# A change to a kernel

A Trainium2 kernel in raw Bass. Each change is traced through the code before it is run; then its result is given, and at the end why.

## The inputs

From the reference program:

~~~python
kernel_name = 'mk_lm_tower_d1_tok_ids1024_r4_bb5fb0'
~~~

The reference program's inputs, by name, type and shape:

~~~text
x: int32 [8, 512]
L0_tok_level_emb: float32 [32, 256]
L0_attn_w_attn: float32 [256, 768]
L0_attn_w_proj: float32 [256, 256]
L0_ffn_w1: float32 [1024, 256]
L0_ffn_conv_w: float32 [1024, 1, 3]
L0_ffn_conv_b: float32 [1024]
L0_ffn_w2: float32 [256, 1024]
~~~

## The kernel

This version passes the check below. Parts that the changes do not touch are left out, as marked.

~~~python
from contextlib import ExitStack
import concourse.bass as bass
from concourse import mybir
ALU = mybir.AluOpType
ACT = mybir.ActivationFunctionType
AX_X = mybir.AxisListType.X
F32 = mybir.dt.float32
BF16 = mybir.dt.bfloat16
F16 = mybir.dt.float16
I32 = mybir.dt.int32
P = 128
B, T = 8, 512
D = 256
H, HD = 16, 16
L = 32
HID = 1024
TT = T // P
DC = D // P
HC = HID // P
QH = P // L
SC = H // QH
SIDE = (1, 2, 3)
EMB_SCALE = 0.15
LN_EPS = 1e-5
QMAX = 127.0
CLIP = 1e-5
ROUND = 12582912.0
LIFT = 256.0
FAR = -(2.0 ** 100)
FINITE = 3.0e38
OPEN = (40.0, 91.0, 123.0)
CLOSE = (41.0, 93.0, 125.0)
KB = len(OPEN + CLOSE) * B
C_ID, C_LEV, C_HEAD8, C_HEAD4, C_SUB1, C_SUB2 = 0, P, P + 1, P + 9, P + 13, P + 14
C_TOKEN, C_SIGN = P + 15, P + 16
C_ALL = P + 24
# ... lines 37 to 54 left out
def stages(i):
    return {k: not isinstance(i, int) or 0 <= i + k < B for k in range(-1, 4)}
def wait(eng, sem, value):
    if isinstance(value, int) and value <= 0:
        return
    eng.wait_ge(sem, value)
def at(t, b, *rest):
    if isinstance(b, int):
        return t[(slice(None), b) + rest]
    v = t[(slice(None), bass.ds(b, 1)) + rest]
    return v.rearrange("p o a -> p (o a)" if len(v.shape) == 3 else "p o a b -> p (o a) b")
def build(nc, x, level_emb, w_attn, w_proj, w1, conv_w, conv_b, w2, cf, ck, out):
    with ExitStack() as ctx:
        def sb(name, shape, dt):
            return ctx.enter_context(nc.sbuf_tensor(name, shape, dt))
        def sem(name):
            return ctx.enter_context(nc.semaphore(name))
        bank = [ctx.enter_context(nc.psum_tensor(f"bank{n}", [P, 512], F32)) for n in range(8)]
# ... lines 73 to 93 left out
        cws = sb("cws", [P, HC, 3], F32)
        cb = sb("cb", [P, HC], F32)
# ... lines 96 to 134 left out
        hid = sb("hid", [P, 2, HC, T], F32)
        expo = [hid[:, r, 0:SC, :] for r in range(2)]
        w1_raw = hid[:, 0, SC:HC, :].rearrange("p c t -> p (c t)")
        w2_raw = hid[:, 1, SC:HC, :].rearrange("p c t -> p (c t)")
        hid_q = [y_norm[:, :, :, :].rearrange("p r t d -> p (r t d)").bitcast(F16).rearrange("p (c t) -> p c t", t=T),
                 sb("hid_q", [P, HC, T], F16)[:, :, :]]
        o_copy = sb("o_copy", [P, TT, D], F32)
        side = sb("side", [P, len(SIDE), T], F32)
        top = sb("top", [P, T], F32)
        ht = sb("ht", [P, 2, 5, TT], F32)
        hscale = sb("hscale", [P, T], F32)
        names = """rows_gate finish_gate o_copied top_scaled last_out last_scaled quantise_gate is_token step_psum w_rounded side_ready side_added low_ready exp_seen lev_side x_in ident_ready emb_in cf_in ck_in wa_in wp_in w1_in w2_in conv_in out_done
            set_up emb_done emb_stat emb_xhat xhat_tp xhat_ready qk_psum q_ready k_ready k_sb v_psum v_ready s_psum s_parts
            s_split tab_ready tab_copied emb_split lev_chain levels_ready wabs wsum_psum wscaled wq_chain wq_ready
# ... lines 149 to 158 left out
        def _(sp):
# ... lines 160 to 168 left out
            sp.dma_start(cw[:, :, :], conv_w).then_inc(s["conv_in"], 16)
            sp.dma_start(cb[:, :], conv_b).then_inc(s["conv_in"], 16)
            with sp.Fori(0, B - 1, 1) as b:
                sp.wait_ge(s["out_ready"], b + 1)
# ... lines 173 to 180 left out
        def _(pe):
# ... lines 182 to 210 left out
            def spread_levels(b):
                wait(pe, s["row_max_ready"], TT * b)
                pick = ident_bf[:, b:b + 1] if isinstance(b, int) else ident_bf[:, bass.ds(b, 1)]
                nc.tensor.matmul(bank[0][:, :], pick.broadcast_to([P, P]), level_rows[:, :],
                                 start=True, stop=True).then_inc(s["level_psum"], 1)
            def score_rows(b, t):
                if t == 0:
                    pe.wait_ge(s["absent_ready"], b + 1)
                else:
                    wait(pe, s["row_max_ready"], TT * b + t - 1)
                nc.tensor.matmul(bank[(t + 1) % 2][:, :], at(onehot, b, slice(t * P, (t + 1) * P)), tab_rows[:, :],
                                 start=True, stop=True).then_inc(s["score_rows"], 1)
            def turn_max(b):
                pe.wait_ge(s["neg_lo_ready"], b + 1)
                wait(pe, s["exp_ready"], SC * b)
                view = bank[2][:, 0:T // 2].bitcast(BF16)
                for t in range(TT):
                    mm = nc.tensor.transpose(view[0:2 * H, t * P:(t + 1) * P],
                                             neg_max[:, t, :, :].rearrange("p a h -> p (a h)"), ident_bf[:, :])
                mm.then_inc(s["neg_psum"], 1)
            def score_cols(b, c):
                if c == 0:
                    pe.wait_ge(s["neg_ready"], b + 1)
                elif c >= 2:
                    pe.wait_ge(s["exp_ready"], SC * b + c - 1)
                o = bank[2 + (c + 1) % 2][:, :]
                nc.tensor.matmul(o, tab_rows[:, c * P:(c + 1) * P], at(onehot, b, slice(None)), start=True, stop=False)
                nc.tensor.matmul(o, head_rows[:, c * P:(c + 1) * P], neg_t[:, :],
                                 start=False, stop=True).then_inc(s["score_cols"], 1)
            def gather_values(b, r, t):
                if t == 0:
                    pe.wait_ge(s["weighted"], 2 * b + 2)
                    wait(pe, s["yt_ready"], 2 * b - 1)
                elif t == 1:
                    wait(pe, s["yt_ready"], 2 * b)
                else:
                    pe.wait_ge(s["y_ready"], TT * b + t - 1)
                w = QH * HD + QH
                for c in range(SC):
                    mm = nc.tensor.matmul(bank[4 + t % 2][:, c * w:(c + 1) * w], expo[r][:, c, t * P:(t + 1) * P],
                                          v_blk[:, c, :], start=True, stop=True)
                mm.then_inc(s["y_psum"], 1)
            def turn_y(b, r, u):
                pe.wait_ge(s["y_ready"], TT * b + 3 + u)
                for t in range(2):
                    for j in range(DC):
                        n = (t * DC + j) * P
                        mm = nc.tensor.transpose(bank[4 + u][:, n:n + P], y_norm[:, r, 2 * u + t, j * P:(j + 1) * P],
                                                 ident)
                mm.then_inc(s["yt_psum"], 1)
            def project(b, u):
                pe.wait_ge(s["yt_ready"], 2 * b + u + 1)
                wait(pe, s["xt_ready"], 2 * (b - 2) + u + 1)
                for t in range(2):
                    n = (2 * u + t) * P
                    o = bank[6 + u][:, t * D:(t + 1) * D]
                    nc.tensor.matmul(o, at(onehot, b, slice(n, n + P)), emb_tab[:, :], start=True, stop=False)
                    for j in range(DC):
                        mm = nc.tensor.matmul(o, y_t[:, u, t, j, :], wp[:, j, :], start=False, stop=(j == DC - 1))
                mm.then_inc(s["h1_psum"], 1)
            def turn_x(b, u):
                if u == 0:
                    pe.wait_ge(s["x_lo_ready"], b + 1)
                last = 2 * (b + 1) + u + 1
                wait(pe, s["h1_ready"], last if not isinstance(b, int) else min(last, 2 * B))
                view = bank[6 + u][:, :].bitcast(F16)
                for t in range(2):
                    for k in range(2 * DC):
                        part = (x_hi, x_lo)[k // DC]
                        n = (t * 2 * DC + k) * P
                        j = k % DC
                        mm = nc.tensor.transpose(view[:, n:n + P], part[:, 2 * u + t, j * P:(j + 1) * P],
                                                 ident_h[:, :])
                mm.then_inc(s["xt_psum"], 1)
            def attend(i, par):
                live = stages(i)
                if live[3]:
                    spread_levels(i + 3)
                for half in range(2):
                    for t in (2 * half, 2 * half + 1):
                        if live[1]:
                            gather_values(i + 1, 1 - par, t)
                    for c in (2 * half, 2 * half + 1):
                        if live[2]:
                            score_cols(i + 2, c)
                if live[3]:
                    score_rows(i + 3, 0)
                    score_rows(i + 3, 1)
                if live[1]:
                    turn_y(i + 1, 1 - par, 0)
                    turn_y(i + 1, 1 - par, 1)
                if live[-1]:
                    turn_x(i - 1, 0)
                    turn_x(i - 1, 1)
                for u in range(2):
                    if live[3]:
                        score_rows(i + 3, 2 + u)
                    if live[1]:
                        project(i + 1, u)
                if live[3]:
                    turn_max(i + 3)
# ... lines 312 to 329 left out
            def expand(b, c):
                if c == 0:
                    pe.wait_ge(s["xt_ready"], 2 * b + 2)
                wait(pe, s["tap_right"], HC * b + c - 3)
                for j in range(DC):
                    for a in range(2):
                        mm = nc.tensor.matmul(bank[c % 4][:, :], w1t[:, j, c * P:(c + 1) * P],
                                              xs_t[:, a * DC + j, bass.ds(b, 1), :].rearrange("p o t -> p (o t)")
                                              if not isinstance(b, int) else xs_t[:, a * DC + j, b, :],
                                              start=(j == 0 and a == 0), stop=(j == DC - 1 and a == 1))
                mm.then_inc(s["p_psum"], 1)
            def turn_top(b):
                pe.wait_ge(s["top_ready"], b + 1)
                wait(pe, s["top_col"], b)
                for t in range(TT):
                    mm = nc.tensor.transpose(bank[4][:, t * P:(t + 1) * P], top[:, t * P:(t + 1) * P], ident)
                mm.then_inc(s["top_psum"], 1)
            def spread_scale(b, r):
                pe.wait_ge(s["hs_chain"], 4 * b + 4)
                wait(pe, s["hs_ready"], b)
                for t in range(TT):
                    mm = nc.tensor.matmul(bank[5][:, t * P:(t + 1) * P],
                                          ht[:, r, 3, t:t + 1].broadcast_to([P, P]), ident, start=True, stop=True)
                mm.then_inc(s["hs_psum"], 1)
            def contract(b, b_par, t):
                if t == 0:
                    pe.wait_ge(s["hid_rounded"], 4 * b + 4)
                    wait(pe, s["o_copied"], TT * b)
                o = bank[6 + t // 2][:, (t % 2) * D:(t % 2 + 1) * D]
                for c in range(HC):
                    mm = nc.tensor.matmul(o, hid_q[b_par][:, c, t * P:(t + 1) * P], w2t[:, c, :],
                                          start=(c == 0), stop=(c == HC - 1))
                mm.then_inc(s["o_psum"], 1)
            def contract_last():
                for q in range(HC // 2):
                    pe.wait_ge(s["hid_rounded"], 4 * (B - 1) + q + 1)
                    if q == 0:
                        pe.wait_ge(s["o_copied"], TT * (B - 1))
                    for t in range(TT):
                        for c in (2 * q, 2 * q + 1):
                            mm = nc.tensor.matmul(bank[(6, 7, 0, 1)[t]][:, 0:D],
                                                  hid_q[(B - 1) % 2][:, c, t * P:(t + 1) * P], w2t[:, c, :],
                                                  start=(c == 0), stop=(c == HC - 1))
                        if q == HC // 2 - 1:
                            mm.then_inc(s["o_psum"], 1)
            def feed(i, par, rows_left=False):
                live = stages(i)
                for c in range(4):
                    if live[2]:
                        expand(i + 2, c)
                if live[1]:
                    turn_top(i + 1)
                    spread_scale(i + 1, 1 - par)
                for q in (2, 3):
                    for c in (2 * q, 2 * q + 1):
                        if live[2]:
                            expand(i + 2, c)
                    if rows_left:
                        turn_x(B - 1, q - 2)
                    else:
                        contract(i, par, 2 * q - 4)
                        contract(i, par, 2 * q - 3)
                if rows_left:
                    pe.wait_ge(s["xt_ready"], 2 * B)
                    for t in range(TT):
                        contract(i, par, t)
            for half in range(2):
                for t in (2 * half, 2 * half + 1):
                    gather_values(B - 2, 0, t)
                for c in (2 * half, 2 * half + 1):
                    score_cols(B - 1, c)
            for u in range(2):
                turn_y(B - 2, 0, u)
            for u in range(2):
                turn_x(B - 4, u)
            pe.wait_ge(s["wq_ready"], 2)
            pe.wait_ge(s["exp_ready"], SC * B)
            pe.wait_ge(s["row_max_ready"], TT * B)
# ... lines 408 to 417 left out
            for u in range(2):
                turn_x(B - 3, u)
            expand(0, 6)
            expand(0, 7)
            for u in range(2):
                project(B - 1, u)
            for c in range(4):
                expand(1, c)
            for u in range(2):
                turn_x(B - 2, u)
            pe.wait_ge(s["yt_ready"], 2 * B)
            turn_top(0)
            spread_scale(0, 0)
            for c in range(4, HC):
                expand(1, c)
            feed(0, 0, rows_left=True)
            with pe.Fori(1, B - 4, 2) as i:
                for k in range(2):
                    feed(i + k, 1 - k)
            feed(B - 3, 1)
            feed(B - 2, 0)
            contract_last()
        @block.scalar
        def _(act):
# ... lines 442 to 456 left out
            def put_max(b):
                act.wait_ge(s["neg_psum"], b + 1)
                nc.scalar.activation(neg_t[:, :], bank[2][0:2 * H, 0:T // 2].bitcast(BF16),
                                     ACT.Copy).then_inc(s["neg_ready"], 1)
            def exponent(b, r, c):
                act.wait_ge(s["score_cols"], SC * b + c + 1)
                nc.scalar.activation(expo[r][:, c, :], bank[2 + (c + 1) % 2][:, :], ACT.Exp).then_inc(s["exp_ready"], 1)
            def put_yt(b, u):
                act.wait_ge(s["yt_psum"], 2 * b + u + 1)
                nc.scalar.activation(y_t[:, u, :, :, :].rearrange("p t c k -> p (t c k)"), bank[4 + u][:, :],
                                     ACT.Copy).then_inc(s["yt_ready"], 1)
            def put_h1(b, u):
                act.wait_ge(s["h1_psum"], 2 * b + u + 1)
                nc.scalar.activation(at(h1, b, slice(2 * u, 2 * u + 2), slice(None)),
                                     bank[6 + u][:, :].rearrange("p (t d) -> p t d", d=D), ACT.Copy).then_inc(s["h1_ready"], 1)
            def layer_norm(b, t):
                if t == 0:
                    act.wait_ge(s["rstd_ready"], 2 * b + 2)
                    act.sem_inc(s["rows_gate"], 1)
                nc.scalar.activation(xn[:, t, :], at(h1, b, t, slice(None)), ACT.Identity, bias=st[:, 6, t:t + 1],
                                     scale=st[:, 5, t:t + 1]).then_inc(s["xn_ready"], 1)
            def round_up(b, t):
                act.wait_ge(s["qs_chain"], 4 * b + 4)
                wait(act, s["x_hi_ready"], TT * b)
                nc.scalar.activation(xr[:, t, :], xn[:, t, :], ACT.Identity, bias=round_col[:, :],
                                     scale=st[:, 11, t:t + 1]).then_inc(s["xr_ready"], 1)
            def put_xt(b, u):
                act.wait_ge(s["xt_psum"], 2 * b + u + 1)
                lo, hi = 2 * u * P, (2 * u + 2) * P
                dst = (xs_t[:, :, b, lo:hi] if isinstance(b, int)
                       else xs_t[:, :, bass.ds(b, 1), lo:hi].rearrange("p k o t -> p k (o t)"))
                nc.scalar.activation(dst.rearrange("p k (t m) -> p t k m", m=P),
                                     bank[6 + u][:, :].bitcast(F16).rearrange("p (t k m) -> p t k m", t=2, k=2 * DC),
                                     ACT.Copy).then_inc(s["xt_ready"], 1)
            def attend(i, par):
                live = stages(i)
                if live[2]:
                    exponent(i + 2, par, 0)
                    exponent(i + 2, par, 1)
                for t in range(TT):
                    if live[0]:
                        layer_norm(i, t)
                if live[2]:
                    exponent(i + 2, par, 2)
                    exponent(i + 2, par, 3)
                for u in range(2):
                    if live[1]:
                        put_yt(i + 1, u)
                for u in range(2):
                    if live[-1]:
                        put_xt(i - 1, u)
                for t in range(TT):
                    if live[0]:
                        round_up(i, t)
                for u in range(2):
                    if live[1]:
                        put_h1(i + 1, u)
                if live[3]:
                    put_max(i + 3)
            def round_weights(n, v):
                act.wait_ge(s["wscaled"], 2)
                nc.scalar.activation(v, v, ACT.Identity, bias=round_col[:, :],
                                     scale=winv[:, n:n + 1]).then_inc(s["w_rounded"], 1)
# ... lines 520 to 532 left out
            def left_tap(b, r, c):
                act.wait_ge(s["p_psum"], HC * b + c + 1)
                if c == SIDE[0]:
                    wait(act, s["side_added"], len(SIDE) * b)
                nc.scalar.activation(side[:, SIDE.index(c), 1:T], bank[c % 4][:, 0:T - 1], ACT.Copy,
                                     scale=cws[:, c, 0:1]).then_inc(s["side_ready"], 1)
            def middle_tap(b, r, c):
                act.wait_ge(s["p_psum"], HC * b + c + 1)
                if c % 2 == 0:
                    wait(act, s["hid_rounded"], 4 * (b - 2) + c // 2 + 1)
                nc.scalar.activation(hid[:, r, c, :], bank[c % 4][:, :], ACT.Identity, bias=cb[:, c:c + 1],
                                     scale=cws[:, c, 1:2]).then_inc(s["tap_mid"], 1)
            def put_o(b, r, t):
                act.wait_ge(s["o_psum"], TT * b + 2 * (t // 2) + 2)
                wait(act, s["out_ready"], b)
                nc.scalar.activation(o_copy[:, t, :], bank[6 + t // 2][:, (t % 2) * D:(t % 2 + 1) * D], ACT.Copy,
                                     scale=ht[:, r, 4, t:t + 1]).then_inc(s["o_copied"], 1)
            def taps(b, r, q):
                for c in (2 * q, 2 * q + 1):
                    if c in SIDE:
                        left_tap(b, r, c)
                    middle_tap(b, r, c)
            def silu(b, r, q):
                act.wait_ge(s["tap_right"], HC * b + 2 * q + 2)
                if any(c in SIDE for c in (2 * q, 2 * q + 1)):
                    act.wait_ge(s["side_added"], len(SIDE) * b + sum(c <= 2 * q + 1 for c in SIDE))
                v = hid[:, r, 2 * q:2 * q + 2, :].rearrange("p c t -> p (c t)")
                nc.scalar.activation(v, v, ACT.Silu).then_inc(s["silu_ready"], 1)
            def put_scale(b):
                act.wait_ge(s["hs_psum"], b + 1)
                wait(act, s["scaled"], 4 * b)
                nc.scalar.activation(hscale[:, :], bank[5][:, :], ACT.Copy).then_inc(s["hs_ready"], 1)
            def feed(i, par, rows_left=False):
                live = stages(i)
                if live[2]:
                    taps(i + 2, par, 0)
                    taps(i + 2, par, 1)
                if live[1]:
                    put_scale(i + 1)
                if live[2]:
                    taps(i + 2, par, 2)
                    silu(i + 2, par, 0)
                    taps(i + 2, par, 3)
                    silu(i + 2, par, 2)
                    silu(i + 2, par, 1)
                    silu(i + 2, par, 3)
                if rows_left:
                    put_xt(B - 1, 0)
                    put_xt(B - 1, 1)
                for t in range(TT):
                    put_o(i, par, t)
            exponent(B - 1, 1, 0)
            exponent(B - 1, 1, 1)
            for t in range(TT):
                layer_norm(B - 3, t)
            exponent(B - 1, 1, 2)
            exponent(B - 1, 1, 3)
            for u in range(2):
                put_yt(B - 2, u)
            for u in range(2):
                put_xt(B - 4, u)
            act.wait_ge(s["y_psum"], TT * (B - 1))
            act.wait_ge(s["wq_ready"], 2)
            act.wait_ge(s["conv_ready"], 1)
            taps(0, 0, 0)
            for t in range(TT):
                round_up(B - 3, t)
            taps(0, 0, 1)
            for u in range(2):
                put_h1(B - 2, u)
            for t in range(TT):
                layer_norm(B - 2, t)
            taps(0, 0, 2)
            silu(0, 0, 0)
            for u in range(2):
                put_yt(B - 1, u)
            silu(0, 0, 1)
            for u in range(2):
                put_xt(B - 3, u)
            taps(0, 0, 3)
            for t in range(TT):
                round_up(B - 2, t)
            silu(0, 0, 2)
            for u in range(2):
                put_h1(B - 1, u)
            silu(0, 0, 3)
            taps(1, 1, 0)
            taps(1, 1, 1)
            for t in range(TT):
                layer_norm(B - 1, t)
            for u in range(2):
                put_xt(B - 2, u)
            put_scale(0)
            taps(1, 1, 2)
            silu(1, 1, 0)
            for t in range(TT):
                round_up(B - 1, t)
            taps(1, 1, 3)
            silu(1, 1, 2)
            silu(1, 1, 1)
            silu(1, 1, 3)
            feed(0, 0, rows_left=True)
            with act.Fori(1, B - 4, 2) as i:
                for k in range(2):
                    feed(i + k, 1 - k)
            feed(B - 3, 1)
            feed(B - 2, 0)
        @block.gpsimd
        def _(pool):
            nc.gpsimd.memset(ones[:, :], 1.0).then_inc(s["set_up"], 1)
            nc.gpsimd.memset(minus_half[:, :], -0.5).then_inc(s["set_up"], 1)
            nc.gpsimd.memset(round_col[:, :], ROUND).then_inc(s["set_up"], 1)
            nc.gpsimd.memset(level_rows[:, :], 0.0).then_inc(s["set_up"], 1)
            nc.gpsimd.memset(emb_tab[:, :], 0.0).then_inc(s["set_up"], 1)
            pool.wait_ge(s["set_up"], 5)
            pool.wait_ge(s["emb_stat"], 3)
            nc.gpsimd.tensor_tensor(emv[:, 3:4], emv[:, 2:3], minus_half[:, 0:1], ALU.pow).then_inc(s["emb_stat"], 1)
            def weigh(b, r, q):
                pool.wait_ge(s["exp_ready"], SC * b + 2 * q + 2)
                e = expo[r][:, 2 * q:2 * q + 2, :]
                nc.gpsimd.tensor_tensor(e, e, count[:, r:r + 1, :].broadcast_to([P, 2, T]),
                                        ALU.mult).then_inc(s["weighted"], 1)
            def root(b):
                pool.wait_ge(s["var_ready"], b + 1)
                nc.gpsimd.tensor_tensor(st[:, 5, :], st[:, 4, :], minus_half[:, :], ALU.pow).then_inc(s["rstd_ready"], 1)
                pool.wait_ge(s["rstd_ready"], 2 * b + 1)
                nc.gpsimd.tensor_tensor(st[:, 6, :], st[:, 7, :], st[:, 5, :], ALU.mult).then_inc(s["rstd_ready"], 1)
            def quantise(b):
                pool.wait_ge(s["xr_ready"], TT * b + TT)
                pool.sem_inc(s["quantise_gate"], 1)
                for t in range(TT):
                    nc.gpsimd.tensor_scalar(xq[:, t, :], xr[:, t, :], -ROUND, st[:, 10, t:t + 1],
                                            ALU.add, ALU.mult).then_inc(s["xq_ready"], 1)
                for t in range(TT):
                    nc.gpsimd.tensor_scalar(x_hi[:, t, :], xr[:, t, :], -ROUND, st[:, 10, t:t + 1],
                                            ALU.add, ALU.mult).then_inc(s["x_hi_ready"], 1)
            def low_part(b):
                pool.wait_ge(s["x_hi_ready"], TT * b + TT)
                nc.gpsimd.tensor_tensor(x_lo[:, :, :], xq[:, :, :], x_hi[:, :, :],
                                        ALU.subtract).then_inc(s["x_lo_ready"], 1)
            def attend(i, par):
                live = stages(i)
                if live[-1]:
                    quantise(i - 1)
                if live[0]:
                    root(i)
                if live[2]:
                    weigh(i + 2, par, 0)
                if live[-1]:
                    low_part(i - 1)
                if live[2]:
                    weigh(i + 2, par, 1)
# ... lines 685 to 687 left out
                for k in range(2):
                    attend(i + k, 1 - k)
            def add_side(b, r, c):
                n = len(SIDE) * b + SIDE.index(c) + 1
                pool.wait_ge(s["side_ready"], n)
                pool.wait_ge(s["tap_right"], HC * b + c + 1)
                nc.gpsimd.tensor_tensor(hid[:, r, c, 1:T], hid[:, r, c, 1:T], side[:, SIDE.index(c), 1:T],
                                        ALU.add).then_inc(s["side_added"], 1)
            def scale_hidden(b, r, q):
                pool.wait_ge(s["hs_ready"], b + 1)
                v = hid[:, r, 2 * q:2 * q + 2, :]
                nc.gpsimd.tensor_tensor(v, v, hscale[:, :].unsqueeze(1).broadcast_to([P, 2, T]),
                                        ALU.mult).then_inc(s["scaled"], 1)
            def finish(b):
                pool.wait_ge(s["o_copied"], TT * b + TT)
                pool.sem_inc(s["finish_gate"], 1)
                rows = at(h1, b, slice(None), slice(None))
                nc.gpsimd.tensor_tensor(rows, rows, o_copy[:, :, :], ALU.add).then_inc(s["out_ready"], 1)
            def feed(i, par, rows_left=False):
                live = stages(i)
                add_side(i + 2, par, SIDE[0])
                scale_hidden(i + 1, 1 - par, 0)
                for c in SIDE[1:]:
                    add_side(i + 2, par, c)
                if rows_left:
                    quantise(B - 1)
                    low_part(B - 1)
                for q in range(1, 4):
                    scale_hidden(i + 1, 1 - par, q)
                finish(i)
            attend(B - 3, 1)
            quantise(B - 3)
            root(B - 2)
            low_part(B - 3)
            for c in SIDE:
                add_side(0, 0, c)
            quantise(B - 2)
            root(B - 1)
            low_part(B - 2)
            add_side(1, 1, SIDE[0])
            scale_hidden(0, 0, 0)
            for c in SIDE[1:]:
                add_side(1, 1, c)
            for q in range(1, 4):
                scale_hidden(0, 0, q)
            feed(0, 0, rows_left=True)
            with pool.Fori(1, B - 4, 2) as i:
                for k in range(2):
                    feed(i + k, 1 - k)
            feed(B - 3, 1)
            scale_hidden(B - 1, 1, 2)
            scale_hidden(B - 1, 1, 3)
            finish(B - 2)
        @block.vector
        def _(dve):
            V = nc.vector
            dve.wait_ge(s["cf_in"], 16)
            V.tensor_copy(ident_h[:, :], ident).then_inc(s["ident_ready"], 1)
            V.tensor_copy(ident_bf[:, :], ident).then_inc(s["ident_ready"], 1)
            dve.wait_ge(s["emb_in"], 16)
            V.tensor_scalar(emb[:, :], emb[:, :], EMB_SCALE, None, ALU.mult).then_inc(s["emb_done"], 1)
            dve.wait_ge(s["emb_done"], 1)
            V.bn_stats(est[:, :], emb[:, :]).then_inc(s["emb_stat"], 1)
            dve.wait_ge(s["emb_stat"], 1)
            V.bn_aggr(emv[:, 0:2], est[:, :]).then_inc(s["emb_stat"], 1)
            dve.wait_ge(s["emb_stat"], 2)
            V.tensor_scalar(emv[:, 2:3], emv[:, 1:2], LN_EPS, None, ALU.add).then_inc(s["emb_stat"], 1)
            V.tensor_copy(sign_bf[:, :], sign).then_inc(s["is_token"], 1)
            dve.wait_ge(s["x_in"], 16)
            V.tensor_scalar(is_token[:, :], ids[:, :], token, None, ALU.is_equal).then_inc(s["is_token"], 1)
            dve.wait_ge(s["emb_stat"], 4)
            V.tensor_scalar(xhat[:, :], emb[:, :], emv[:, 0:1], emv[:, 3:4], ALU.subtract,
                            ALU.mult).then_inc(s["emb_xhat"], 1)
            V.memset(y_row, 0.0).then_inc(s["lev_chain"], 1)
            dve.wait_ge(s["step_psum"], 1)
            dve.wait_ge(s["lev_chain"], 1)
            V.tensor_tensor_scan(c_sum, bank[6][0:B, :], y_row, 0.0, ALU.add, ALU.add).then_inc(s["lev_chain"], 1)
            dve.wait_ge(s["lev_chain"], 2)
            V.tensor_scalar(y_low, c_sum, -1.0, None, ALU.mult).then_inc(s["lev_chain"], 1)
            V.tensor_scalar(y_high, c_sum, -1.0, float(L - 1), ALU.mult, ALU.add).then_inc(s["lev_chain"], 1)
            dve.wait_ge(s["lev_chain"], 4)
            V.tensor_tensor_scan(y_row, y_low, y_high, 0.0, ALU.max, ALU.min).then_inc(s["lev_chain"], 1)
            dve.wait_ge(s["set_up"], 5)
            dve.wait_ge(s["lev_chain"], 5)
            V.tensor_tensor(level_rows[0:B, :], y_row, c_sum, ALU.add).then_inc(s["levels_ready"], 1)
            def split(src, dst, n, ready, rows):
                V.tensor_copy(t1[:, 0:n], src).then_inc(ready, 1)
                dve.wait_ge(ready, 1)
                V.scalar_tensor_tensor(r1[:, 0:n], t1[:, 0:n], sub1, src, ALU.mult, ALU.add).then_inc(ready, 1)
                dve.wait_ge(ready, 2)
                V.tensor_copy(t2[:, 0:n], r1[:, 0:n]).then_inc(ready, 1)
                dve.wait_ge(ready, 3)
                V.scalar_tensor_tensor(r2[:, 0:n], t2[:, 0:n], sub2, r1[:, 0:n], ALU.mult, ALU.add).then_inc(ready, 1)
                dve.wait_ge(ready, 4)
                V.tensor_copy(dst, r2[0:rows, 0:n]).then_inc(ready, 1)
                dve.wait_ge(ready, 5)
# ... lines 784 to 797 left out
            def mark_levels(b, r):
                dve.wait_ge(s["level_psum"], b + 1)
                V.tensor_scalar(at(onehot, b, slice(None)), bank[0][:, :], lev_col, None,
                                ALU.is_equal).then_inc(s["onehot_ready"], 1)
                dve.wait_ge(s["onehot_ready"], b + 1)
                V.tensor_tensor_scan(count[:, r, :], at(onehot, b, slice(None)), at(onehot, b, slice(None)), 0.0,
                                     ALU.add, ALU.max).then_inc(s["count_ready"], 1)
                dve.wait_ge(s["count_ready"], b + 1)
                V.tensor_scalar(at(onehot[3 * L:P], b, slice(None)), count[3 * L:P, r, :], 0.0, None,
                                ALU.is_equal).then_inc(s["absent_ready"], 1)
            def find_max(b, t):
                dve.wait_ge(s["score_rows"], TT * b + t + 1)
                V.tensor_reduce(row_max[:, t, :], bank[(t + 1) % 2][:, :].rearrange("p (h l) -> p h l", l=L),
                                AX_X, ALU.max).then_inc(s["row_max_ready"], 1)
            def negate_max(b):
                dve.wait_ge(s["row_max_ready"], TT * b + TT)
                V.tensor_scalar(neg_max[:, :, 0, :], row_max[:, :, :], -1.0, None, ALU.mult).then_inc(s["neg_hi_ready"], 1)
                dve.wait_ge(s["neg_hi_ready"], b + 1)
                V.scalar_tensor_tensor(neg_max[:, :, 1, :], row_max[:, :, :], -1.0, neg_max[:, :, 0, :],
                                       ALU.mult, ALU.subtract).then_inc(s["neg_lo_ready"], 1)
            def normalise(b, r, t):
                w = QH * HD + QH
                view = bank[4 + t % 2][:, 0:SC * w].rearrange("p (c w) -> p c w", w=w)
                dve.wait_ge(s["y_psum"], TT * b + t + 1)
                V.reciprocal(rden[:, t, :].rearrange("p (c j) -> p c j", j=QH),
                             view[:, :, QH * HD:]).then_inc(s["rden_ready"], 1)
                dve.wait_ge(s["rden_ready"], TT * b + t + 1)
                V.tensor_tensor(y_norm[:, r, t, :].rearrange("p (c j d) -> p c j d", j=QH, d=HD),
                                view[:, :, 0:QH * HD].rearrange("p c (j d) -> p c j d", d=HD),
                                rden[:, t, :].rearrange("p (c j) -> p c j", j=QH).unsqueeze(3).broadcast_to([P, SC, QH, HD]),
                                ALU.mult).then_inc(s["y_ready"], 1)
            def h1_tile(b, t):
                return at(h1, b, t, slice(None))
# ... lines 831 to 846 left out
            def find_amax(b):
                dve.wait_ge(s["xn_ready"], TT * b + TT)
                V.tensor_reduce(st[:, 8, :], xn[:, :, :], AX_X, ALU.max, apply_absolute_value=True).then_inc(s["xn_max"], 1)
                dve.wait_ge(s["xn_max"], b + 1)
                V.tensor_scalar(st[:, 9, :], st[:, 8, :], CLIP, None, ALU.max).then_inc(s["qs_chain"], 1)
                dve.wait_ge(s["qs_chain"], 4 * b + 1)
                V.reciprocal(st[:, 8, :], st[:, 9, :]).then_inc(s["qs_chain"], 1)
                V.tensor_scalar(st[:, 10, :], st[:, 9, :], LIFT / QMAX, None, ALU.mult).then_inc(s["qs_chain"], 1)
                dve.wait_ge(s["qs_chain"], 4 * b + 3)
                V.tensor_scalar(st[:, 11, :], st[:, 8, :], QMAX, None, ALU.mult).then_inc(s["qs_chain"], 1)
            def attend(i, par):
                live = stages(i)
                if live[0]:
                    variance(i)
                if live[1]:
                    normalise(i + 1, 1 - par, 0)
                    normalise(i + 1, 1 - par, 1)
                if live[3]:
                    mark_levels(i + 3, 1 - par)
                if live[1]:
                    normalise(i + 1, 1 - par, 2)
                    normalise(i + 1, 1 - par, 3)
                if live[3]:
                    find_max(i + 3, 0)
                    find_max(i + 3, 1)
                if live[0]:
                    find_amax(i)
                if live[3]:
                    find_max(i + 3, 2)
                    find_max(i + 3, 3)
                    negate_max(i + 3)
            attend(-3, 1)
            dve.wait_ge(s["wsum_psum"], 1)
            V.tensor_scalar(wscale[:, :], bank[7][:, 0:2], 1.0 / (D * HID), CLIP, ALU.mult, ALU.max).then_inc(s["wscaled"], 1)
            dve.wait_ge(s["wscaled"], 1)
            V.reciprocal(winv[:, :], wscale[:, :]).then_inc(s["wscaled"], 1)
            dve.wait_ge(s["conv_in"], 32)
            V.tensor_scalar(cws[:, :, :], cw[:, :, :], wscale[:, 0:1], 1.0 / LIFT, ALU.mult, ALU.mult).then_inc(s["conv_ready"], 1)
            split(emb[:, :], emb_tab[0:3 * L, :], D, s["emb_split"], 3 * L)
            attend(-2, 0)
            for n, (v, q) in enumerate(((w1_raw, w1t), (w2_raw, w2t))):
# ... lines 888 to 890 left out
                dve.wait_ge(s["wq_chain"], n + 1)
                V.tensor_scalar(f, f, -1.0, None, ALU.max).then_inc(s["wq_ready"], 1)
            attend(-1, 1)
            attend(0, 0)
# ... lines 895 to 898 left out
            def outer_taps(b, r, q):
                pair = (2 * q, 2 * q + 1)
                left = [c for c in range(HC) if c not in SIDE]
                for c in pair:
                    if c in left:
                        dve.wait_ge(s["tap_mid"], HC * b + c + 1)
                        V.scalar_tensor_tensor(hid[:, r, c, 1:T], bank[c % 4][:, 0:T - 1], cws[:, c, 0:1],
                                               hid[:, r, c, 1:T], ALU.mult, ALU.add).then_inc(s["tap_left"], 1)
                for c in pair:
                    if c in left:
                        dve.wait_ge(s["tap_left"], len(left) * b + left.index(c) + 1)
                    else:
                        dve.wait_ge(s["tap_mid"], HC * b + c + 1)
                    V.scalar_tensor_tensor(hid[:, r, c, 0:T - 1], bank[c % 4][:, 1:T], cws[:, c, 2:3],
                                           hid[:, r, c, 0:T - 1], ALU.mult, ALU.add).then_inc(s["tap_right"], 1)
            def find_top(b, r):
                dve.wait_ge(s["silu_ready"], 4 * b + 4)
                wait(dve, s["top_psum"], b)
                V.tensor_reduce(top[:, :], hid[:, r, :, :].rearrange("p c t -> p t c"), AX_X, ALU.max,
                                apply_absolute_value=True).then_inc(s["top_ready"], 1)
            def hidden_scale(b, r):
                dve.wait_ge(s["top_psum"], b + 1)
                V.tensor_reduce(ht[:, r, 0, :], bank[4][:, :].rearrange("p (t k) -> p t k", k=P), AX_X,
                                ALU.max).then_inc(s["top_col"], 1)
                dve.wait_ge(s["top_col"], b + 1)
                V.tensor_scalar(ht[:, r, 1, :], ht[:, r, 0, :], CLIP, None, ALU.max).then_inc(s["hs_chain"], 1)
                dve.wait_ge(s["hs_chain"], 4 * b + 1)
                wait(dve, s["o_copied"], TT * (b - 1))
                V.reciprocal(ht[:, r, 2, :], ht[:, r, 1, :]).then_inc(s["hs_chain"], 1)
                V.tensor_scalar(ht[:, r, 4, :], ht[:, r, 1, :], wscale[:, 1:2], 1.0 / QMAX, ALU.mult,
                                ALU.mult).then_inc(s["hs_chain"], 1)
                dve.wait_ge(s["hs_chain"], 4 * b + 3)
                V.tensor_scalar(ht[:, r, 3, :], ht[:, r, 2, :], QMAX, None, ALU.mult).then_inc(s["hs_chain"], 1)
            def finish_last(t):
                r = (B - 1) % 2
                dve.wait_ge(s["o_psum"], TT * (B - 1) + t + 1)
                V.scalar_tensor_tensor(h1[:, B - 1, t, :], bank[(6, 7, 0, 1)[t]][:, 0:D], ht[:, r, 4, t:t + 1],
                                       h1[:, B - 1, t, :], ALU.mult, ALU.add).then_inc(s["last_out"], 1)
            def scale_last(q):
                dve.wait_ge(s["hs_ready"], B)
                v = hid[:, (B - 1) % 2, 2 * q:2 * q + 2, :]
                V.tensor_tensor(v, v, hscale[:, :].unsqueeze(1).broadcast_to([P, 2, T]),
                                ALU.mult).then_inc(s["last_scaled"], 1)
            def round_last(q):
                if q < 2:
                    dve.wait_ge(s["last_scaled"], q + 1)
                else:
                    dve.wait_ge(s["scaled"], 4 * (B - 1) + q - 1)
                round_part(B - 1, 1, q)
            def round_part(b, r, q):
                V.tensor_scalar(hid_q[r][:, 2 * q:2 * q + 2, :], hid[:, r, 2 * q:2 * q + 2, :], ROUND, ROUND,
                                ALU.add, ALU.subtract).then_inc(s["hid_rounded"], 1)
            def round_hidden(b, r, q):
                dve.wait_ge(s["scaled"], 4 * b + q + 1)
                if q == 0:
                    wait(dve, s["o_psum"], TT * (b - 1))
                round_part(b, r, q)
            def feed(i, par):
                find_top(i + 1, 1 - par)
                round_hidden(i, par, 1)
                hidden_scale(i + 1, 1 - par)
                outer_taps(i + 2, par, 0)
                round_hidden(i, par, 2)
                round_hidden(i, par, 3)
                outer_taps(i + 2, par, 1)
                outer_taps(i + 2, par, 2)
                outer_taps(i + 2, par, 3)
                round_hidden(i + 1, 1 - par, 0)
            outer_taps(0, 0, 0)
            outer_taps(0, 0, 1)
            variance(B - 2)
# ... lines 970 to 986 left out
            with dve.Fori(1, B - 4, 2) as i:
                for k in range(2):
                    feed(i + k, 1 - k)
            feed(B - 3, 1)
            find_top(B - 1, 1)
            round_hidden(B - 2, 0, 1)
            hidden_scale(B - 1, 1)
            round_hidden(B - 2, 0, 2)
            round_hidden(B - 2, 0, 3)
            scale_last(0)
            scale_last(1)
            for q in range(HC // 2):
                round_last(q)
            for t in range(TT):
                finish_last(t)
_INS = ["x", "L0_tok_level_emb", "L0_attn_w_attn", "L0_attn_w_proj", "L0_ffn_w1", "L0_ffn_conv_w", "L0_ffn_conv_b",
        "L0_ffn_w2"]
def kernel(**inputs):
# ... lines 1005 to 1009 left out
    def chunks(a):
        return a.reshape(a.shape[0] // P, P, -1).transpose(1, 0, 2)
# ... lines 1012 to 1024 left out
    args = [nc.dram_tensor(n, a.shape, mybir.dt.from_np(a.dtype), kind="ExternalInput").ap()
            for n, a in arrays.items()]
    out = nc.dram_tensor("out_0", (B, T, D), F32, kind="ExternalOutput").ap()
# ... lines 1028 to 1031 left out
~~~

## The check

Each version is built for the chip and then run in the instruction-level simulator with its race detector on. The run must end, and the outputs must be finite and agree with the reference within bounds. A version can fail by a data race, a semaphore race, a deadlock, NaN or inf, wrong values, a read of memory that it has not written, or a refusal by the build. The simulator fills memory that was never written with NaN and refuses most reads of bytes that still belong to an earlier tile.

## Change 1, to the kernel above

~~~diff
--- before.py
+++ after.py
@@ -139,6 +139,7 @@
         hid_q = [y_norm[:, :, :, :].rearrange("p r t d -> p (r t d)").bitcast(F16).rearrange("p (c t) -> p c t", t=T),
                  sb("hid_q", [P, HC, T], F16)[:, :, :]]
         o_copy = sb("o_copy", [P, TT, D], F32)
+        pre = sb("pre", [P, 4, T], F32)
         side = sb("side", [P, len(SIDE), T], F32)
         top = sb("top", [P, T], F32)
         ht = sb("ht", [P, 2, 5, TT], F32)
@@ -374,25 +375,24 @@
                             mm.then_inc(s["o_psum"], 1)
             def feed(i, par, rows_left=False):
                 live = stages(i)
-                for c in range(4):
+                for c in range(2, 6):
                     if live[2]:
                         expand(i + 2, c)
                 if live[1]:
                     turn_top(i + 1)
                     spread_scale(i + 1, 1 - par)
-                for q in (2, 3):
-                    for c in (2 * q, 2 * q + 1):
-                        if live[2]:
-                            expand(i + 2, c)
-                    if rows_left:
-                        turn_x(B - 1, q - 2)
-                    else:
-                        contract(i, par, 2 * q - 4)
-                        contract(i, par, 2 * q - 3)
+                for c in (6, 7):
+                    if live[2]:
+                        expand(i + 2, c)
                 if rows_left:
+                    turn_x(B - 1, 0)
+                    turn_x(B - 1, 1)
                     pe.wait_ge(s["xt_ready"], 2 * B)
-                    for t in range(TT):
-                        contract(i, par, t)
+                for t in range(TT):
+                    contract(i, par, t)
+                for c in range(2):
+                    if live[3]:
+                        expand(i + 3, c)
             for half in range(2):
                 for t in (2 * half, 2 * half + 1):
                     gather_values(B - 2, 0, t)
@@ -421,15 +421,19 @@
             expand(0, 7)
             for u in range(2):
                 project(B - 1, u)
-            for c in range(4):
+            expand(1, 0)
+            expand(1, 1)
+            for c in range(2, 6):
                 expand(1, c)
             for u in range(2):
                 turn_x(B - 2, u)
             pe.wait_ge(s["yt_ready"], 2 * B)
             turn_top(0)
             spread_scale(0, 0)
-            for c in range(4, HC):
-                expand(1, c)
+            expand(1, 6)
+            expand(1, 7)
+            expand(2, 0)
+            expand(2, 1)
             feed(0, 0, rows_left=True)
             with pe.Fori(1, B - 4, 2) as i:
                 for k in range(2):
@@ -539,8 +543,8 @@
             def middle_tap(b, r, c):
                 act.wait_ge(s["p_psum"], HC * b + c + 1)
                 if c % 2 == 0:
-                    wait(act, s["hid_rounded"], 4 * (b - 2) + c // 2 + 1)
-                nc.scalar.activation(hid[:, r, c, :], bank[c % 4][:, :], ACT.Identity, bias=cb[:, c:c + 1],
+                    wait(act, s["silu_ready"], 4 * b + c // 2 - 1)
+                nc.scalar.activation(pre[:, c % 4, :], bank[c % 4][:, :], ACT.Identity, bias=cb[:, c:c + 1],
                                      scale=cws[:, c, 1:2]).then_inc(s["tap_mid"], 1)
             def put_o(b, r, t):
                 act.wait_ge(s["o_psum"], TT * b + 2 * (t // 2) + 2)
@@ -556,26 +560,30 @@
                 act.wait_ge(s["tap_right"], HC * b + 2 * q + 2)
                 if any(c in SIDE for c in (2 * q, 2 * q + 1)):
                     act.wait_ge(s["side_added"], len(SIDE) * b + sum(c <= 2 * q + 1 for c in SIDE))
-                v = hid[:, r, 2 * q:2 * q + 2, :].rearrange("p c t -> p (c t)")
-                nc.scalar.activation(v, v, ACT.Silu).then_inc(s["silu_ready"], 1)
+                wait(act, s["hid_rounded"], 4 * (b - 2) + q + 1)
+                k = 2 * (q % 2)
+                nc.scalar.activation(hid[:, r, 2 * q:2 * q + 2, :].rearrange("p c t -> p (c t)"),
+                                     pre[:, k:k + 2, :].rearrange("p c t -> p (c t)"), ACT.Silu).then_inc(s["silu_ready"], 1)
             def put_scale(b):
                 act.wait_ge(s["hs_psum"], b + 1)
                 wait(act, s["scaled"], 4 * b)
                 nc.scalar.activation(hscale[:, :], bank[5][:, :], ACT.Copy).then_inc(s["hs_ready"], 1)
             def feed(i, par, rows_left=False):
                 live = stages(i)
+                if live[1]:
+                    silu(i + 1, 1 - par, 3)
                 if live[2]:
-                    taps(i + 2, par, 0)
                     taps(i + 2, par, 1)
+                    silu(i + 2, par, 0)
+                    taps(i + 2, par, 2)
                 if live[1]:
                     put_scale(i + 1)
                 if live[2]:
-                    taps(i + 2, par, 2)
-                    silu(i + 2, par, 0)
+                    silu(i + 2, par, 1)
                     taps(i + 2, par, 3)
                     silu(i + 2, par, 2)
-                    silu(i + 2, par, 1)
-                    silu(i + 2, par, 3)
+                if live[3]:
+                    taps(i + 3, 1 - par, 0)
                 if rows_left:
                     put_xt(B - 1, 0)
                     put_xt(B - 1, 1)
@@ -591,8 +599,6 @@
                 put_yt(B - 2, u)
             for u in range(2):
                 put_xt(B - 4, u)
-            act.wait_ge(s["y_psum"], TT * (B - 1))
-            act.wait_ge(s["wq_ready"], 2)
             act.wait_ge(s["conv_ready"], 1)
             taps(0, 0, 0)
             for t in range(TT):
@@ -602,17 +608,19 @@
                 put_h1(B - 2, u)
             for t in range(TT):
                 layer_norm(B - 2, t)
+            act.wait_ge(s["y_psum"], TT * (B - 1))
+            act.wait_ge(s["wq_ready"], 2)
+            silu(0, 0, 0)
             taps(0, 0, 2)
-            silu(0, 0, 0)
             for u in range(2):
                 put_yt(B - 1, u)
             silu(0, 0, 1)
+            taps(0, 0, 3)
             for u in range(2):
                 put_xt(B - 3, u)
-            taps(0, 0, 3)
+            silu(0, 0, 2)
             for t in range(TT):
                 round_up(B - 2, t)
-            silu(0, 0, 2)
             for u in range(2):
                 put_h1(B - 1, u)
             silu(0, 0, 3)
@@ -620,17 +628,18 @@
             taps(1, 1, 1)
             for t in range(TT):
                 layer_norm(B - 1, t)
+            act.wait_ge(s["y_psum"], TT * B)
+            silu(1, 1, 0)
+            taps(1, 1, 2)
             for u in range(2):
                 put_xt(B - 2, u)
             put_scale(0)
-            taps(1, 1, 2)
-            silu(1, 1, 0)
+            silu(1, 1, 1)
             for t in range(TT):
                 round_up(B - 1, t)
             taps(1, 1, 3)
             silu(1, 1, 2)
-            silu(1, 1, 1)
-            silu(1, 1, 3)
+            taps(2, 0, 0)
             feed(0, 0, rows_left=True)
             with act.Fori(1, B - 4, 2) as i:
                 for k in range(2):
@@ -691,7 +700,7 @@
                 n = len(SIDE) * b + SIDE.index(c) + 1
                 pool.wait_ge(s["side_ready"], n)
                 pool.wait_ge(s["tap_right"], HC * b + c + 1)
-                nc.gpsimd.tensor_tensor(hid[:, r, c, 1:T], hid[:, r, c, 1:T], side[:, SIDE.index(c), 1:T],
+                nc.gpsimd.tensor_tensor(pre[:, c % 4, 1:T], pre[:, c % 4, 1:T], side[:, SIDE.index(c), 1:T],
                                         ALU.add).then_inc(s["side_added"], 1)
             def scale_hidden(b, r, q):
                 pool.wait_ge(s["hs_ready"], b + 1)
@@ -705,16 +714,22 @@
                 nc.gpsimd.tensor_tensor(rows, rows, o_copy[:, :, :], ALU.add).then_inc(s["out_ready"], 1)
             def feed(i, par, rows_left=False):
                 live = stages(i)
-                add_side(i + 2, par, SIDE[0])
-                scale_hidden(i + 1, 1 - par, 0)
+                for c in SIDE[:1]:
+                    if live[2]:
+                        add_side(i + 2, par, c)
+                if live[0]:
+                    scale_hidden(i, par, 3)
+                if live[-1]:
+                    finish(i - 1)
                 for c in SIDE[1:]:
-                    add_side(i + 2, par, c)
+                    if live[2]:
+                        add_side(i + 2, par, c)
                 if rows_left:
                     quantise(B - 1)
                     low_part(B - 1)
-                for q in range(1, 4):
-                    scale_hidden(i + 1, 1 - par, q)
-                finish(i)
+                if live[1]:
+                    for q in range(3):
+                        scale_hidden(i + 1, 1 - par, q)
             attend(B - 3, 1)
             quantise(B - 3)
             root(B - 2)
@@ -723,18 +738,19 @@
                 add_side(0, 0, c)
             quantise(B - 2)
             root(B - 1)
+            add_side(1, 1, SIDE[0])
             low_part(B - 2)
-            add_side(1, 1, SIDE[0])
-            scale_hidden(0, 0, 0)
             for c in SIDE[1:]:
                 add_side(1, 1, c)
-            for q in range(1, 4):
+            for q in range(3):
                 scale_hidden(0, 0, q)
             feed(0, 0, rows_left=True)
             with pool.Fori(1, B - 4, 2) as i:
                 for k in range(2):
                     feed(i + k, 1 - k)
             feed(B - 3, 1)
+            scale_hidden(B - 2, 0, 3)
+            finish(B - 3)
             scale_hidden(B - 1, 1, 2)
             scale_hidden(B - 1, 1, 3)
             finish(B - 2)
@@ -902,15 +918,15 @@
                 for c in pair:
                     if c in left:
                         dve.wait_ge(s["tap_mid"], HC * b + c + 1)
-                        V.scalar_tensor_tensor(hid[:, r, c, 1:T], bank[c % 4][:, 0:T - 1], cws[:, c, 0:1],
-                                               hid[:, r, c, 1:T], ALU.mult, ALU.add).then_inc(s["tap_left"], 1)
+                        V.scalar_tensor_tensor(pre[:, c % 4, 1:T], bank[c % 4][:, 0:T - 1], cws[:, c, 0:1],
+                                               pre[:, c % 4, 1:T], ALU.mult, ALU.add).then_inc(s["tap_left"], 1)
                 for c in pair:
                     if c in left:
                         dve.wait_ge(s["tap_left"], len(left) * b + left.index(c) + 1)
                     else:
                         dve.wait_ge(s["tap_mid"], HC * b + c + 1)
-                    V.scalar_tensor_tensor(hid[:, r, c, 0:T - 1], bank[c % 4][:, 1:T], cws[:, c, 2:3],
-                                           hid[:, r, c, 0:T - 1], ALU.mult, ALU.add).then_inc(s["tap_right"], 1)
+                    V.scalar_tensor_tensor(pre[:, c % 4, 0:T - 1], bank[c % 4][:, 1:T], cws[:, c, 2:3],
+                                           pre[:, c % 4, 0:T - 1], ALU.mult, ALU.add).then_inc(s["tap_right"], 1)
             def find_top(b, r):
                 dve.wait_ge(s["silu_ready"], 4 * b + 4)
                 wait(dve, s["top_psum"], b)
@@ -954,13 +970,13 @@
                     wait(dve, s["o_psum"], TT * (b - 1))
                 round_part(b, r, q)
             def feed(i, par):
+                outer_taps(i + 2, par, 0)
+                round_hidden(i, par, 1)
                 find_top(i + 1, 1 - par)
-                round_hidden(i, par, 1)
+                round_hidden(i, par, 2)
                 hidden_scale(i + 1, 1 - par)
-                outer_taps(i + 2, par, 0)
-                round_hidden(i, par, 2)
+                outer_taps(i + 2, par, 1)
                 round_hidden(i, par, 3)
-                outer_taps(i + 2, par, 1)
                 outer_taps(i + 2, par, 2)
                 outer_taps(i + 2, par, 3)
                 round_hidden(i + 1, 1 - par, 0)
@@ -990,9 +1006,9 @@
             feed(B - 3, 1)
             find_top(B - 1, 1)
             round_hidden(B - 2, 0, 1)
-            hidden_scale(B - 1, 1)
             round_hidden(B - 2, 0, 2)
             round_hidden(B - 2, 0, 3)
+            hidden_scale(B - 1, 1)
             scale_last(0)
             scale_last(1)
             for q in range(HC // 2):
~~~

### Trace

**Step 1. The hunks in order.**
- Buffer `pre`, `[P, 4, T]` F32, 8 KiB per partition, is new.
- PE `feed`: `expand(i + 2, c)` for c = 2..5, then top and scale, then c = 6, 7, then `turn_x` and the `xt_ready` wait (first trip only), then `contract`, then `expand(i + 3, 0..1)`. Banks 0-3 and 4-7; `p_psum`, `tap_right`, `xt_ready`.
- PE prologue: `expand(1, 2..5)` before `turn_x(B - 2)`; `expand(2, 0)` and `expand(2, 1)` before `feed(0, ...)`.
- ACT `middle_tap` writes `pre[:, c % 4, :]` and waits on `silu_ready`.
- ACT `silu` reads `pre`, writes `hid`, waits on `hid_rounded`.
- ACT `feed` and prologue are reordered; `taps(i + 3, 1 - par, 0)` moves into `feed(i)`; the `y_psum` and `wq_ready` waits move to just before the first `silu`.
- Pool `add_side` works on `pre`; `feed` delays `scale_hidden(i, par, 3)` and `finish(i - 1)` by one trip.
- DVE `outer_taps` works on `pre`; `feed` and the tail are reordered.

**Step 2. Can a slot of `pre` be overwritten before its silu has read it?** `middle_tap` at even c waits `silu_ready >= 4 * b + c // 2 - 1`.
- b=2, c=0: 7, so silu(1, q=2), the last reader of slots 0 and 1, is done.
- b=2, c=2: 8, silu(1, 3), the last reader of slots 2 and 3.
- b=2, c=4: 9, silu(2, 0). c=6: 10, silu(2, 1).

The counts need silus in the order q = 0, 1, 2, 3. ACT now issues 0, 1, 2, 3 in the prologue and in `feed` (with q=3 at the start of the next trip). The slot reuse is covered by `wait(act, s["silu_ready"], 4 * b + c // 2 - 1)`.

**Step 3. Who writes `pre` before its first read?** `middle_tap` writes all T columns of a slot; `outer_taps` waits `tap_mid`, `add_side` waits `tap_right`, and `silu` waits `tap_right` and `side_added`. Written before read.

**Step 4. Does silu overwrite `hid` while it is in use?** Batch b writes the half that batch b-2 used. `wait(act, s["hid_rounded"], 4 * (b - 2) + q + 1)` waits for the rounding of the same q, the last read of that part. Against `expo`, silu(0) waits `y_psum >= 28`, the gathers of batches 0..6, and silu(1, 1, 0) waits 32, all eight batches. `w1_raw` and `w2_raw` are covered by `wq_ready >= 2`. These close.

**Step 5. Are banks 0-3 reused in order?** `expand(b, c)` waits `tap_right >= HC * b + c - 3`. `expand(2, 0)` waits 13, which is chunk (1, 4), the previous user of bank 0. `expand(3, 0)` waits 21, chunk (2, 4). The bank order is unchanged, since chunks still run in sequence.

**Step 6. Does a middle trip move, i=2?** ACT `silu(3, ..., 3)` needs `tap_right` 32, given by the previous DVE feed, and `hid_rounded` 8, given in DVE feed 1. DVE `outer_taps(4, ..., 0)` needs the taps that ACT feed 1 did last. PE `expand(4, 5)` waits `tap_right` 34, which that `outer_taps` supplies. `find_top(3)` then has its `silu_ready` 16. `hidden_scale(3)` gets `turn_top`; `outer_taps(4, ..., 1)` follows and releases PE chunks 6 and 7. `contract(2)` waits `hid_rounded` 12; DVE rounds q=3 after Pool's `scale_hidden(2, ..., 3)`. Then `expand(5, 0)` runs and ACT `taps(5, ..., 0)` gets `p_psum` 41. A middle trip has no cycle in the printed lines.

**Step 7. Does the first trip, with `rows_left=True`, also move?** Here PE and ACT carry extra row work. PE at i=0, after `expand(2, 7)`:

`turn_x(B - 1, 0)`, `turn_x(B - 1, 1)`, `pe.wait_ge(s["xt_ready"], 2 * B)`, `contract(0, ...)` four times, and only then `expand(i + 3, c)`, that is `expand(3, 0)` and `expand(3, 1)`.

ACT at i=0, after `silu(2, ..., 2)`:

`taps(i + 3, 1 - par, 0)`, that is `taps(3, 1, 0)`, and only then `put_xt(B - 1, 0)` and `put_xt(B - 1, 1)`.

`stages(0)[3]` is `0 <= 3 < 8`, so both the taps and the expands are live.

**Step 8. What value does each wait need?** `taps(3, 1, 0)` starts with c=0, not in `SIDE`, so `middle_tap` executes `act.wait_ge(s["p_psum"], HC * b + c + 1)`, which is 25. `p_psum` is raised by `expand` once per chunk. Before PE reaches its `xt_ready` wait, batches 0, 1 and 2 have given 8 each: batch 2 as `expand(2, 0..1)` in the prologue and c = 2..7 in `feed(0)`. The total is 24. The 25th is `expand(3, 0)`, behind the `xt_ready` wait.

The PE wait needs `xt_ready >= 16`. `put_xt` raises it once per u; batches 0..6 give 14. The last two are `put_xt(B - 1, 0)` and `put_xt(B - 1, 1)`, printed only in the `rows_left` branch of ACT `feed`, behind `taps(3, 1, 0)`.

So ACT waits for 25 with 24 reached, and PE waits for 16 with 14 reached. Each missing increment stands behind the other engine's wait.

**Step 9. Could either engine pass its wait out of order?** The Trainium skill's PSUM page states that the ScalarE queue is strict FIFO and that TensorE only lets weight loads overlap, with matmuls starting and completing in program order. A `wait_ge` on the engine's own stream holds the later instructions. No other printed engine raises `p_psum` or `xt_ready`. Before the change, `feed(0)` asked ACT only for taps of batch 2, all produced before the `xt_ready` wait, so this cycle is new.

**Step 10. Remaining places.** Pool's `quantise(B - 1)` in `feed(0)` waits on `xr_ready`, which ACT gave before `feed`, so it does not break the cycle. `put_scale(b)` waits `scaled >= 4 * b`; Pool issues `scale_hidden(i, par, 3)` early enough. The DVE prologue is partly left out: if `hidden_scale(0, 0)` preceded `outer_taps(1, 1, 0)` there, PE's `expand(1, 5)` would stall too; that is not decided here. The space total cannot be formed.

**Step 11. Weighing.** Slots, banks and aliases close. The cycle in `feed(0, 0, rows_left=True)` between ACT's `p_psum` 25 and PE's `xt_ready` 16 holds on every schedule, since it follows from program order alone. No data fault was found ahead of it. The forecast is that the run stops with PE and ACT waiting on each other.

Verdict before the run: it deadlocks (chance of passing: 3 in 100).

### Result

The version deadlocked.

~~~text
DeadlockException: Deadlock detected!
simulate(): machine quiescent with 6 timeline(s) still parked — deadlock:
  Core 0: ACT waits for PE, PE waits for ACT.
  The program has branches, so an instruction said to be still to come may never run.
  Core 0: ACT is stuck at I-2047 (EventSemaphore, just before kernel.py:547): p_psum (Sem186) is 24 and must be >= 25. PE I-1044 (Matmult, kernel.py:337) would add 1, but comes 37 instructions after I-1006, where PE is stuck; 23 more instructions would add to it.
  Core 0: PE is stuck at I-1006 (EventSemaphore, just before kernel.py:361): xt_ready (Sem185) is 14 and must be >= 16. ACT I-2055 (Activation, kernel.py:492) would add 1, but comes 5 instructions after I-2047, where ACT is stuck; 1 more instruction would add to it.
  Core 0: SP is stuck at I-3721 (FusedRegOps, just before kernel.py:174): out_ready (Sem200) is 0 and must be >= 1. PL I-2605 (TensorTensor, kernel.py:714) would add 1, but comes 7 instructions after I-3805, where PL is stuck; 4 more instructions would add to it.
  Core 0: PL is stuck at I-3805 (FusedRegOps, just before kernel.py:703): side_ready (Sem110) is 9 and must be >= 10. ACT I-2051 (Activation, kernel.py:541) would add 1, but comes 3 instructions after I-2047, where ACT is stuck; 8 more instructions would add to it.
  Core 0: DVE is stuck at I-3434 (TensorScalarPtr, kernel.py:921): tap_mid (Sem187) is 24 and must be >= 25. ACT I-2048 (Activation, kernel.py:547) would add 1, but comes 1 instruction after I-2047, where ACT is stuck; 23 more instructions would add to it.
~~~

## Trying a fix

Steps 7 and 8 found this fault. The message repeats it: ACT is stuck on `p_psum` 24 against 25 and PE on `xt_ready` 14 against 16. Copying the last rows before `taps(3, 1, 0)` supplies both missing increments and keeps PE's new order.

~~~diff
--- before.py
+++ after.py
@@ -583,9 +583,9 @@
                     taps(i + 2, par, 3)
                     silu(i + 2, par, 2)
-                if live[3]:
-                    taps(i + 3, 1 - par, 0)
                 if rows_left:
                     put_xt(B - 1, 0)
                     put_xt(B - 1, 1)
+                if live[3]:
+                    taps(i + 3, 1 - par, 0)
                 for t in range(TT):
                     put_o(i, par, t)
~~~

Both `turn_x(B - 1, u)` calls precede PE's wait, so `put_xt` can raise `xt_ready` to 16. PE then contracts batch 0 and reaches `expand(3, 0)`, whose `tap_right` 21 comes from `outer_taps(2, 0, 2)`. Counts and space stay as they were. Later trips, never yet run, could still hide a race or a wrong value; traced through the printed waits, the tail's `scaled` 29 and the delayed `finish` calls close. Chance of passing: 87 in 100.

The patched version passed the check.

The patched version passed, so the run bears out the new order of ACT's first trip and the trips behind it; the patched version was not run on a chip. The patch cures the fault and gives up nothing, since `expand(3, 0)` stood behind the `xt_ready` wait anyway. The call of `outer_taps(2, 0, 2)` that the try relies on stands in left-out DVE lines. The message shows that it had run, since DVE had gone on to wait for `tap_mid` 25, the first chunk of batch 3.

## Why change 1 failed

The rule comes from the code and the message: a wait cannot be met by an increment that stands behind it on a circle of in-order streams. Before the change `expand(3, 0)` stood behind PE's `xt_ready` wait too, but ACT asked for it only after both `put_xt`. A chip would hang as well (not run): the Trainium skill's page on debugging hangs lists unsatisfiable semaphore waits as a cause.

The trace in hindsight. The forecast was right. Steps 7 and 8 decided it, with the order on each engine in the `rows_left` trip and then the two counts. Step 6's account of a middle trip holds in the patched version, which keeps that order and passed. Step 10 left one doubt on partly left-out DVE prologue lines, whether `hidden_scale(0, 0)` might stall `expand(1, 5)`; the failing run got past it, since `p_psum` reached 24. Step 10 was also right about Pool: it stopped only in its next trip, in `add_side(3, ..., 1)`.

To carry over. When work for a later batch is moved to the end of a software-pipelined trip, place it on each engine relative to the special first-trip work too, and compare both orders: here PE put the new work after the `xt_ready` wait while ACT put it before the instructions that satisfy that wait.
